# A change to a kernel

A Trainium2 kernel in raw Bass for eight cores. Each change is traced through the code before it is run; then its result is given, and at the end why.

## The inputs

From the reference program:

~~~python
kernel_name = 'mk_seq_postln_d1_jaxref_1024_c9778b'
def setup_inputs(seed: int = 0):
    np.random.seed(seed)
    _w = jnp.asarray
    def _L0_attn_setup():
        import jax, jax.numpy as jnp
        import numpy as np
        HEADS = 16
        DIM_HEAD = 64
        WINDOW = 128
        LOOK_BACKWARD = 1
        LOOK_FORWARD = 0
        THETA = 10000.0
        PAD_VALUE = -1
        def look_around(x, backward, forward, pad_value, axis):
            w = x.shape[axis]
            size = backward + forward + 1
            pads = [(0, 0)] * x.ndim
            pads[axis] = (backward, forward)
            p = jnp.pad(x, pads, constant_values=pad_value)
            segs = [jax.lax.slice_in_dim(p, s, s + w, axis=axis) for s in range(size)]
            return jnp.concatenate(segs, axis=axis + 1)
        def rotate_half(t):
            t1, t2 = jnp.split(t, 2, axis=-1)
            return jnp.concatenate([-t2, t1], axis=-1)
        key = jax.random.key(seed)
        k1, k2, k3 = jax.random.split(key, 3)
        dim = 1024
        x = jax.random.normal(k1, (4, 4096, dim), dtype=jnp.float32)
        W_qkv = jax.random.normal(k2, (dim, 3 * HEADS * DIM_HEAD), dtype=jnp.float32) * dim ** (-0.5)
        W_out = jax.random.normal(k3, (HEADS * DIM_HEAD, dim), dtype=jnp.float32) * (HEADS * DIM_HEAD) ** (-0.5)
        return {'x': x, 'W_qkv': W_qkv, 'W_out': W_out}
    _L0_attn_in = _L0_attn_setup()
    def _L0_ffn_setup():
        import jax, jax.numpy as jnp
        import numpy as np
        DIM = 1024
        HIDDEN = 3072
        SCALE = 1.0 / 127.0
        def _dequant(w_int, dtype):
            return w_int.astype(dtype) * jnp.asarray(SCALE, dtype)
        key = jax.random.key(seed)
        k_x, k_g, k_u, k_d = jax.random.split(key, 4)
        x = jax.random.normal(k_x, (4, 2048, DIM), dtype=jnp.float32)
        w_gate = jax.random.randint(k_g, (HIDDEN, DIM), -127, 128, dtype=jnp.int32)
        w_up = jax.random.randint(k_u, (HIDDEN, DIM), -127, 128, dtype=jnp.int32)
        w_down = jax.random.randint(k_d, (DIM, HIDDEN), -127, 128, dtype=jnp.int32)
        return {'x': x, 'w_gate': w_gate, 'w_up': w_up, 'w_down': w_down}
    _L0_ffn_in = _L0_ffn_setup()
    _d = {
        "L0_attn_x": _L0_attn_in["x"],
        "L0_attn_W_qkv": _L0_attn_in["W_qkv"],
        "L0_attn_W_out": _L0_attn_in["W_out"],
        "L0_ffn_w_gate": _L0_ffn_in["w_gate"],
        "L0_ffn_w_up": _L0_ffn_in["w_up"],
        "L0_ffn_w_down": _L0_ffn_in["w_down"],
    }
    _x0 = _d["L0_attn_x"]
    _d["L0_attn_x"] = jax.random.normal(jax.random.fold_in(jax.random.key(seed), 1), (16, 2048, 1024), dtype=_x0.dtype)
    del _x0
    return _d
~~~

## The kernel

This version passes the check below.

~~~python
import numpy as np
import ml_dtypes
import concourse.bass as bass
import concourse.mybir as mybir
from concourse.bass_utils import run_bass_kernel_spmd
from contextlib import ExitStack
F32 = mybir.dt.float32
F16 = mybir.dt.float16
BF16 = mybir.dt.bfloat16
I32 = mybir.dt.int32
AF = mybir.ActivationFunctionType
ALU = mybir.AluOpType
NCORES = 8
B, S, D = 16, 2048, 1024
H, DH, WS = 16, 64, 128
HID = 3072
SEQ_PER_CORE = B // NCORES
TOK = SEQ_PER_CORE * S
TILE = 512
NT = TOK // TILE
TPS = NT // SEQ_PER_CORE
WPT = TILE // WS
DC = D // 128
HC = HID // 128
NPAIR = 8
NQKV = 24
LEAD = 7
THETA = 10000.0
ESHIFT = 5.0
EPS = 1e-5
QKV_BANK = [0, 1, 2, 3] + [(4, 6, 7, 5)[i % 4] for i in range(20)]
D_BANK = [6, 7, 6, 7, 6, 7, 6, 7]
O_BANK = [[7, 6], [7, 6], [7, 6], [6, 7]]
def _host_tables():
    inv_freq = 1.0 / THETA ** (np.arange(0, DH, 2, dtype=np.float64) / DH)
    d_in_head = np.arange(128) % 64
    freq_p = inv_freq[d_in_head % 32]
    ang = np.arange(S, dtype=np.float64)[None, :] * freq_p[:, None]
    sign = np.where(d_in_head < 32, -1.0, 1.0)[:, None]
    cs = np.stack([np.cos(ang).reshape(128, TPS, TILE), (np.sin(ang) * sign).reshape(128, TPS, TILE)], axis=2)
    j = np.arange(128)[:, None]
    i = np.arange(128)[None, :]
    tabs = {
        "cs": np.ascontiguousarray(cs.transpose(1, 0, 2, 3).reshape(TPS, 128, 2 * TILE)).astype(np.float16),
        "mask": np.concatenate([(j >= i), (j <= i)], axis=1).astype(np.float16) * np.float16(65504.0),
        "id16": np.eye(128).astype(np.float16),
        "idbf": np.eye(128).astype(ml_dtypes.bfloat16),
    }
    consts = np.zeros((128, 8), dtype=np.float32)
    consts[:, 0] = -ESHIFT
    consts[:, 1] = 1.0 / 127.0
    consts[:, 2] = 1.0 / (127.0 * 127.0)
    consts[:, 3] = EPS
    consts[:, 4] = -0.5
    consts[:, 5] = DH ** (-0.5)
    tabs["consts"] = consts
    return tabs
def build_core_program():
    nc = bass.Bass("TRN2", target_bir_lowering=False)
    x_fm = nc.dram_tensor("x_fm", [SEQ_PER_CORE, D, S], F32, kind="ExternalInput").ap()
    x_tm = nc.dram_tensor("x_tm", [SEQ_PER_CORE, S, D], F32, kind="ExternalInput").ap()
    wqk_d = nc.dram_tensor("wqk_d", [16, 128, 1024], F32, kind="ExternalInput").ap()
    wv_d = nc.dram_tensor("wv_d", [8, 128, 1024], F32, kind="ExternalInput").ap()
    wo_d = nc.dram_tensor("wo_d", [8, 128, 1024], F32, kind="ExternalInput").ap()
    wgu_d = nc.dram_tensor("wgu_d", [HC, 128, 2048], I32, kind="ExternalInput").ap()
    wd_d = nc.dram_tensor("wd_d", [HC, 128, 1024], I32, kind="ExternalInput").ap()
    out_tm = nc.dram_tensor("out_tm", [SEQ_PER_CORE, S, D], F32, kind="ExternalOutput").ap()
    wqk_sc = nc.dram_tensor("wqk_sc", [16, 128, 1024], F16, kind="Internal").ap()
    wgu_sc = nc.dram_tensor("wgu_sc", [HC, 128, 2048], BF16, kind="Internal").ap()
    cst = {k: nc.inline_tensor(v, "c_" + k).ap() for k, v in _host_tables().items()}
    with ExitStack() as top:
        sb = lambda name, shape, dt: top.enter_context(nc.sbuf_tensor(name, shape, dt))
        consts = sb("consts", [128, 8], F32)
        mask = sb("mask", [128, 256], F16)
        id16 = sb("id16", [128, 128], F16)
        idbf = sb("idbf", [128, 128], BF16)
        cs = sb("cs", [128, 2 * TILE], F16)
        wv = sb("wv", [128, 8 * 1024], F16)
        wo = sb("wo", [128, 8 * 1024], F16)
        wd = sb("wd", [128, HC * 1024], BF16)
        gu = [sb(f"gu{i}", [128, 2048], BF16) for i in range(3)]
        qk = [sb(f"qk{i}", [128, 1024], F16) for i in range(3)]
        h_sb = sb("h_sb", [128, HC * TILE], BF16)
        x16 = sb("x16", [128, DC * TILE], F16)
        q_sb = sb("q_sb", [128, DC * TILE], F16)
        k_sb = sb("k_sb", [128, DC * 640], F16)
        vhat = sb("vhat", [128, 5 * 1040], F16)
        qraw = [sb(f"qraw{i}", [128, 1024], F16) for i in range(2)]
        rotb = [sb(f"rotb{i}", [128, 1024], F16) for i in range(2)]
        pt = [sb(f"pt{i}", [128, 1024], F16) for i in range(2)]
        attn_tm = sb("attn_tm", [128, 1024], F16)
        attn_fm = sb("attn_fm", [128, 1024], F16)
        xt = [sb(f"xt{i}", [128, 1024], F16) for i in range(2)]
        r1 = sb("r1", [128, 1024], F16)
        y_tm = sb("y_tm", [128, WPT * 1024], BF16)
        y_fm = sb("y_fm", [128, DC * TILE], BF16)
        r2 = [sb(f"r2_{i}", [128, 1024], F32) for i in range(2)]
        recb = sb("recb", [128, 8], F32)
        st1 = sb("st1", [128, 12], F32)
        ag1 = sb("ag1", [128, 2], F32)
        rs1 = sb("rs1", [128, 2], F32)
        st2 = sb("st2", [128, 12], F32)
        ag2 = sb("ag2", [128, 2], F32)
        rs2 = sb("rs2", [128, 2], F32)
        ps = lambda name, shape: top.enter_context(nc.psum_tensor(name, shape, F32))
        sc = ps("sc", [128, 2048])
        pvb = ps("pvb", [128, 1024])
        dn = ps("dn", [128, 1024])
        def bank(b):
            if b < 4:
                return sc[:, b * 512:(b + 1) * 512]
            if b < 6:
                return pvb[:, (b - 4) * 512:(b - 3) * 512]
            return dn[:, (b - 6) * 512:(b - 5) * 512]
        names = ["const", "tab", "ones", "x16", "wv", "wo", "wd0", "wd1", "qkc",
                 "qk_mm", "v_mm", "s_mm", "pv_mm", "t_mm", "o_mm", "ty_mm", "g_mm", "u_mm", "d_mm",
                 "qk_ev", "v_ev", "exp", "t_ev", "ty_ev", "silu", "ln1", "rstd1", "ln2", "rstd2",
                 "rope_c", "rope_s", "rope", "mask", "rec", "nrm", "r1", "bn1", "ag1", "y", "h",
                 "r2", "bn2", "ag2", "fin", "carry"]
        names += [f"{n}{i}" for n in ("gu_ld", "qk_ld", "qk1_ld") for i in range(3)]
        names += [f"{n}{i}" for n in ("rot", "xt_ld", "out_st") for i in range(2)]
        names += [f"q0_ld{i}" for i in range(16)]
        names += [f"gu_cv{i}" for i in range(12)]
        G = {n: top.enter_context(nc.semaphore("s_" + n)) for n in names}
        gu_ld = [G[f"gu_ld{i}"] for i in range(3)]
        qk_ld = [G[f"qk_ld{i}"] for i in range(3)]
        qk1_ld = [G[f"qk1_ld{i}"] for i in range(3)]
        rot = [G[f"rot{i}"] for i in range(2)]
        xt_ld = [G[f"xt_ld{i}"] for i in range(2)]
        out_st = [G[f"out_st{i}"] for i in range(2)]
        q0_ld = [G[f"q0_ld{i}"] for i in range(16)]
        a_sb = [pt[i].ap().bitcast(BF16)[:, 0:TILE] for i in range(2)]
        gu_cv = [G[f"gu_cv{i}"] for i in range(12)]
        h16 = h_sb.ap().bitcast(F16)
        q0_home = [h16[:, i * 1024:(i + 1) * 1024] for i in range(12)]
        q0_home += [gu[i // 2].ap().bitcast(F16)[:, (i % 2) * 1024:(i % 2 + 1) * 1024] for i in range(4)]
        k3 = k_sb.ap().rearrange("p (c n) -> p c n", c=DC)
        q3 = q_sb.ap().rearrange("p (c n) -> p c n", c=DC)
        y3 = y_fm.ap().rearrange("p (c n) -> p c n", c=DC)
        v4 = vhat.ap().rearrange("p (s h c) -> p s h c", s=5, h=H)
        pv3 = pvb.ap().rearrange("p (h c) -> p h c", h=8)
        tr16 = pvb.ap().bitcast(F16)[:, 0:1024]
        trbf = pvb.ap().bitcast(BF16)[:, 1024:2048]
        cosb = cs[:, 0:TILE].unsqueeze(1).broadcast_to([128, 2, TILE])
        sinb = cs[:, TILE:2 * TILE].unsqueeze(1).broadcast_to([128, 2, TILE])
        maskb = mask.ap().unsqueeze(1).broadcast_to([128, 4, 256])
        def rows_of(t, w):
            c0 = (t % TPS) * TILE + w * 128
            return t // TPS, c0, c0 + 128
        def on_tensor(e):
            def qkv(t, i):
                dst = bank(QKV_BANK[i])
                if i == 0:
                    e.wait_ge(G["x16"], 16 * 2 * (t + 1))
                if i == 5 and t:
                    e.wait_ge(G["r1"], 8 * (t - 1) + 7)
                if i == 6 and t:
                    e.wait_ge(G["r1"], 8 * (t - 1) + 8)
                if i >= 8:
                    if i - 4 < 16:
                        e.wait_ge(G["qk_ev"], 16 * t + i - 3)
                    else:
                        e.wait_ge(G["v_ev"], 8 * t + i - 19)
                if i < 16:
                    if t == 0:
                        wt = q0_home[i]
                        e.wait_ge(q0_ld[i], 16)
                    else:
                        n = 16 * (t - 1) + i
                        wt = qk[n % 3]
                        if t == 1:
                            e.wait_ge(qk1_ld[n % 3], 16 * (n // 3 + 1))
                        else:
                            e.wait_ge(qk_ld[n % 3], 16 * len(range(n % 3, n + 1, 3)) - 16 * len(range(n % 3, 16, 3)))
                    for dc in range(DC):
                        mm = e.matmul(out=dst, lhsT=wt[:, dc * 128:(dc + 1) * 128],
                                      rhs=x16[:, dc * TILE:(dc + 1) * TILE],
                                      start=(dc == 0), stop=(dc == DC - 1))
                    mm.then_inc(G["qk_mm"], 1)
                else:
                    w, half = (i - 16) // 2, i % 2
                    if t == 0 and i == 16:
                        e.wait_ge(G["wv"], 16 * 8)
                    for dc in range(DC):
                        mm = e.matmul(out=dst, lhsT=x16[:, dc * TILE + w * 128:dc * TILE + (w + 1) * 128],
                                      rhs=wv[:, dc * 1024 + half * 512:dc * 1024 + (half + 1) * 512],
                                      start=(dc == 0), stop=(dc == DC - 1))
                    mm.then_inc(G["v_mm"], 1)
            def scores(t, u):
                w, g = u // 4, u % 4
                sb0 = (u % 2) * 1024
                if u < 2 and t:
                    e.wait_ge(G["h"], 24 * t - 1 + u)
                for pp in range(2):
                    c = 2 * g + pp
                    for blk in range(2):
                        if blk == 0 and w == 0 and t % TPS == 0:
                            continue
                        for sub in range(2):
                            o0 = sb0 + sub * 512 + pp * 256 + blk * 128
                            k0 = c * 640 + (w + blk) * 128
                            q0 = c * TILE + w * 128
                            mm = e.matmul(out=sc[:, o0:o0 + 128],
                                          lhsT=k_sb[sub * 64:sub * 64 + 64, k0:k0 + 128],
                                          rhs=q_sb[sub * 64:sub * 64 + 64, q0:q0 + 128],
                                          start=True, stop=True)
                mm.then_inc(G["s_mm"], 1)
            def pv(t, p):
                e.wait_ge(G["mask"], 16 * t + 2 * p + 2)
                for u in (2 * p, 2 * p + 1):
                    w, g = u // 4, u % 4
                    for hh in range(4):
                        hd = 4 * g + hh
                        pc = (hh % 2) * 512 + (hh // 2) * 256
                        o0 = (u % 2) * 512 + hh * 128
                        for blk in range(2):
                            only = w == 0 and t % TPS == 0
                            if blk == 0 and only:
                                continue
                            mm = e.matmul(out=pvb[:, o0:o0 + 65],
                                          lhsT=pt[u % 2][:, pc + blk * 128:pc + (blk + 1) * 128],
                                          rhs=v4[:, w + blk, hd, :],
                                          start=(blk == 0 or only), stop=(blk == 1))
                mm.then_inc(G["pv_mm"], 1)
            def down(t, p, c0, c1):
                w, half = p // 2, p % 2
                if p == 0 and c0 == 0:
                    e.wait_ge(G["h"], 24 * (t + 1) - 4)
                    if t == 0:
                        e.wait_ge(G["wd0"], 16 * 12)
                        e.wait_ge(G["wd1"], 16 * 12)
                if p == 0 and c0 <= HC - 4 < c1:
                    late = True
                else:
                    late = False
                for hc in range(c0, c1):
                    if late and hc == HC - 4:
                        e.wait_ge(G["h"], 24 * (t + 1))
                    mm = e.matmul(out=bank(D_BANK[p]),
                                  lhsT=h_sb[:, hc * TILE + w * 128:hc * TILE + (w + 1) * 128],
                                  rhs=wd[:, hc * 1024 + half * 512:hc * 1024 + (half + 1) * 512],
                                  start=(hc == 0), stop=(hc == HC - 1))
                if c1 == HC:
                    mm.then_inc(G["d_mm"], 1)
            def d_bank_free(t, p):
                if t == NT:
                    if p >= 2:
                        e.wait_ge(G["r2"], 8 * (t - 1) + p - 1)
                    return
                if p == 2:
                    e.wait_ge(G["r2"], 8 * (t - 1) + 1)
                elif p >= 3:
                    e.wait_ge(G["r1"], 8 * t + {3: 1, 4: 2, 5: 3, 6: 4, 7: 5}[p])
            def transp(t, w):
                e.wait_ge(G["nrm"], 8 * t + 2 * w + 2)
                for dc in range(DC):
                    mm = e.transpose(out=tr16[:, dc * 128:(dc + 1) * 128],
                                     in_=attn_tm[:, dc * 128:(dc + 1) * 128], identity=id16[:])
                mm.then_inc(G["t_mm"], 1)
            def outp(t, w):
                e.wait_ge(G["t_ev"], 4 * t + w + 1)
                if t == 0 and w == 0:
                    e.wait_ge(G["wo"], 16 * 8)
                for half in range(2):
                    if t:
                        if w < 3:
                            e.wait_ge(G["r2"], 8 * (t - 1) + 2 * w + 2 + half)
                        elif half == 0:
                            e.wait_ge(G["r1"], 8 * t + 6)
                        else:
                            e.wait_ge(G["r2"], 8 * (t - 1) + 8)
                    elif w:
                        e.wait_ge(G["r1"], 8 * t + 2 * w - 1 + half if w < 3 else 8 * t + 6 - half)
                    for f in range(DC):
                        mm = e.matmul(out=bank(O_BANK[w][half]), lhsT=attn_fm[:, f * 128:(f + 1) * 128],
                                      rhs=wo[:, f * 1024 + half * 512:f * 1024 + (half + 1) * 512],
                                      start=(f == 0), stop=(f == DC - 1))
                    mm.then_inc(G["o_mm"], 1)
            def y_transp(t, w):
                e.wait_ge(G["y"], 4 * t + w + 1)
                for dc in range(DC):
                    mm = e.transpose(out=trbf[:, dc * 128:(dc + 1) * 128],
                                     in_=y_tm[:, w * 1024 + dc * 128:w * 1024 + (dc + 1) * 128],
                                     identity=idbf[:])
                mm.then_inc(G["ty_mm"], 1)
            def gate_up(t, hc):
                n = 24 * t + hc
                b0 = 2 * (hc % 2)
                if hc == 0:
                    e.wait_ge(G["ty_ev"], 4 * (t + 1))
                elif hc >= 2:
                    e.wait_ge(G["h"], n - 1)
                e.wait_ge(gu_ld[n % 3], 16 * (n // 3 + 1))
                for part in range(2):
                    for dc in range(DC):
                        mm = e.matmul(out=bank(b0 + part),
                                      lhsT=gu[n % 3][:, part * 1024 + dc * 128:part * 1024 + (dc + 1) * 128],
                                      rhs=y_fm[:, dc * TILE:(dc + 1) * TILE],
                                      start=(dc == 0), stop=(dc == DC - 1))
                    mm.then_inc(G["g_mm"] if part == 0 else G["u_mm"], 1)
            e.wait_ge(G["const"], 16 * 4)
            for i in range(NQKV):
                qkv(0, i)
            for t in range(NT + 1):
                prev = t - 1
                if t == NT:
                    for p in range(NPAIR):
                        d_bank_free(t, p)
                        down(prev, p, 0, HC)
                    break
                e.wait_ge(G["v_ev"], 8 * (t + 1))
                e.wait_ge(G["rope"], 8 * (t + 1))
                for p in range(NPAIR):
                    if p:
                        if p >= 3 and p % 2 == 1:
                            e.wait_ge(G["t_ev"], 4 * t + (p - 3) // 2 + 1)
                        elif p >= 4:
                            e.wait_ge(G["ty_ev"], 4 * t + (p - 4) // 2 + 1)
                        pv(t, p - 1)
                    scores(t, 2 * p)
                    if p == 0:
                        if t:
                            down(prev, 0, 0, HC // 2)
                        scores(t, 1)
                        if t:
                            down(prev, 0, HC // 2, HC)
                        continue
                    scores(t, 2 * p + 1)
                    if p % 2 == 0:
                        w = (p - 2) // 2
                        if t:
                            d_bank_free(t, p)
                            down(prev, p, 0, HC // 2)
                        transp(t, w)
                        if t:
                            down(prev, p, HC // 2, HC)
                        outp(t, w)
                    else:
                        if t:
                            d_bank_free(t, p)
                            down(prev, p, 0, HC)
                        if p >= 3:
                            y_transp(t, (p - 3) // 2)
                e.wait_ge(G["ty_ev"], 4 * t + 3)
                pv(t, 7)
                nxt = t + 1 < NT
                if nxt:
                    qkv(t + 1, 0)
                    qkv(t + 1, 1)
                transp(t, 3)
                if nxt:
                    qkv(t + 1, 2)
                outp(t, 3)
                if nxt:
                    qkv(t + 1, 3)
                    qkv(t + 1, 4)
                    qkv(t + 1, 5)
                y_transp(t, 3)
                if nxt:
                    qkv(t + 1, 6)
                for hc in range(HC):
                    gate_up(t, hc)
                    if nxt and LEAD + hc < NQKV:
                        qkv(t + 1, LEAD + hc)
        def on_scalar(e):
            def qkv_out(t, i):
                src = bank(QKV_BANK[i])
                if i < 16:
                    j = i // 2
                    e.wait_ge(G["qk_mm"], 16 * t + i + 1)
                    if i % 2 == 0 and 8 * t + j >= 2:
                        e.wait_ge(G["rope"], 8 * t + j - 1)
                    e.copy(out=qraw[j % 2][:, (i % 2) * 512:(i % 2 + 1) * 512], in_=src).then_inc(G["qk_ev"], 1)
                else:
                    w, half = (i - 16) // 2, i % 2
                    if t == 0 and i == 16:
                        e.wait_ge(G["ones"], 1)
                    e.wait_ge(G["v_mm"], 8 * t + i - 15)
                    e.copy(out=v4[:, 1 + w, 8 * half:8 * half + 8, 0:64],
                           in_=src.rearrange("p (h c) -> p h c", h=8)).then_inc(G["v_ev"], 1)
            def exp(t, u):
                sb0 = (u % 2) * 1024
                e.wait_ge(G["s_mm"], 16 * t + u + 1)
                if u < 4 and t % TPS == 0:
                    e.activation(out=pt[u % 2].ap().rearrange("p (x c) -> p x c", c=256)[:, :, 128:256],
                                 in_=sc[:, sb0:sb0 + 1024].rearrange("p (x c) -> p x c", c=256)[:, :, 128:256],
                                 func=AF.Exp, bias=consts[:, 0:1],
                                 scale=consts[:, 5:6]).then_inc(G["exp"], 1)
                else:
                    e.activation(out=pt[u % 2][:], in_=sc[:, sb0:sb0 + 1024], func=AF.Exp,
                                 bias=consts[:, 0:1], scale=consts[:, 5:6]).then_inc(G["exp"], 1)
            def t_out(t, w):
                e.wait_ge(G["t_mm"], 4 * t + w + 1)
                e.copy(out=attn_fm[:], in_=tr16).then_inc(G["t_ev"], 1)
            def ty_out(t, w):
                e.wait_ge(G["ty_mm"], 4 * t + w + 1)
                e.copy(out=y3[:, :, w * 128:(w + 1) * 128],
                       in_=trbf.rearrange("p (c n) -> p c n", c=DC)).then_inc(G["ty_ev"], 1)
            def rstd_1(t, w):
                n = 4 * t + w
                e.wait_ge(G["ag1"], n + 1)
                e.activation(out=rs1[:, 0:1], in_=ag1[:, 1:2], func=AF.Ln,
                             bias=consts[:, 3:4]).then_inc(G["ln1"], 1)
                e.wait_ge(G["ln1"], n + 1)
                e.activation(out=rs1[:, 1:2], in_=rs1[:, 0:1], func=AF.Exp,
                             scale=consts[:, 4:5]).then_inc(G["rstd1"], 1)
            def rstd_2(t, w):
                n = 4 * t + w
                e.wait_ge(G["ag2"], n + 1)
                e.activation(out=rs2[:, 0:1], in_=ag2[:, 1:2], func=AF.Ln,
                             bias=consts[:, 3:4]).then_inc(G["ln2"], 1)
                e.wait_ge(G["ln2"], n + 1)
                e.activation(out=rs2[:, 1:2], in_=rs2[:, 0:1], func=AF.Exp,
                             scale=consts[:, 4:5]).then_inc(G["rstd2"], 1)
            def silu(t, hc):
                n = 24 * t + hc
                e.wait_ge(G["g_mm"], n + 1)
                if n >= 2:
                    e.wait_ge(G["h"], n - 1)
                e.activation(out=a_sb[hc % 2], in_=bank(2 * (hc % 2)), func=AF.Silu,
                             scale=consts[:, 1:2]).then_inc(G["silu"], 1)
            e.wait_ge(G["const"], 16 * 4)
            for i in range(NQKV):
                qkv_out(0, i)
            for t in range(NT):
                nxt = t + 1 < NT
                for p in range(NPAIR):
                    exp(t, 2 * p)
                    exp(t, 2 * p + 1)
                    if p % 2 == 0 and p >= 2:
                        if t:
                            rstd_2(t - 1, (p - 2) // 2)
                        t_out(t, (p - 2) // 2)
                    elif p >= 3:
                        rstd_1(t, (p - 3) // 2)
                        ty_out(t, (p - 3) // 2)
                if nxt:
                    qkv_out(t + 1, 0)
                if t:
                    rstd_2(t - 1, 3)
                if nxt:
                    qkv_out(t + 1, 1)
                t_out(t, 3)
                if nxt:
                    qkv_out(t + 1, 2)
                    qkv_out(t + 1, 3)
                rstd_1(t, 3)
                if nxt:
                    qkv_out(t + 1, 4)
                    qkv_out(t + 1, 5)
                ty_out(t, 3)
                if nxt:
                    qkv_out(t + 1, 6)
                for hc in range(HC):
                    silu(t, hc)
                    if nxt and LEAD + hc < NQKV:
                        qkv_out(t + 1, LEAD + hc)
            for w in range(WPT):
                rstd_2(NT - 1, w)
        def on_vector(e):
            def rope_dst(j):
                if j < 4:
                    return k3[:, 2 * j:2 * j + 2, 128:640]
                return q3[:, 2 * j - 8:2 * j - 6, :]
            def rope_cos(t, j):
                if j == 0:
                    e.wait_ge(G["tab"], 16 * (t + 1))
                e.wait_ge(G["qk_ev"], 16 * t + 2 * j + 2)
                e.tensor_tensor(out=rope_dst(j), in0=qraw[j % 2].ap().rearrange("p (c n) -> p c n", c=2),
                                in1=cosb, op=ALU.mult).then_inc(G["rope_c"], 1)
            def rope_sin(t, j):
                n = 8 * t + j
                rb = rotb[j % 2].ap().rearrange("p (c n) -> p c n", c=2)
                e.wait_ge(rot[j % 2], 64 * (n // 2 + 1))
                e.tensor_tensor(out=rb, in0=rb, in1=sinb, op=ALU.mult).then_inc(G["rope_s"], 1)
                e.wait_ge(G["rope_s"], n + 1)
                e.tensor_tensor(out=rope_dst(j), in0=rope_dst(j), in1=rb, op=ALU.add).then_inc(G["rope"], 1)
            def mask_p(t, u):
                e.wait_ge(G["exp"], 16 * t + u + 1)
                p3 = pt[u % 2].ap().rearrange("p (x c) -> p x c", c=256)
                if u < 4 and t % TPS == 0:
                    e.tensor_tensor(out=p3[:, :, 128:256], in0=p3[:, :, 128:256], in1=maskb[:, :, 128:256],
                                    op=ALU.min).then_inc(G["mask"], 1)
                else:
                    e.tensor_tensor(out=p3, in0=p3, in1=maskb, op=ALU.min).then_inc(G["mask"], 1)
            def norm_p(t, p):
                n = 8 * t + p
                e.wait_ge(G["pv_mm"], n + 1)
                e.reciprocal(out=recb.ap().unsqueeze(2), in_=pv3[:, :, 64:65]).then_inc(G["rec"], 1)
                e.wait_ge(G["rec"], n + 1)
                half = p % 2
                e.tensor_tensor(out=attn_tm[:, half * 512:(half + 1) * 512].rearrange("p (h c) -> p h c", h=8),
                                in0=pv3[:, :, 0:64], in1=recb.ap().unsqueeze(2).broadcast_to([128, 8, 64]),
                                op=ALU.mult).then_inc(G["nrm"], 1)
            def res_1(t, w, half):
                n = 4 * t + w
                if half == 0:
                    e.wait_ge(xt_ld[n % 2], 16 * (n // 2 + 1))
                hs = slice(half * 512, (half + 1) * 512)
                e.wait_ge(G["o_mm"], 2 * n + half + 1)
                e.tensor_tensor(out=r1[:, hs], in0=bank(O_BANK[w][half]), in1=xt[n % 2][:, hs],
                                op=ALU.add).then_inc(G["r1"], 1)
                e.wait_ge(G["r1"], 2 * n + half + 1)
                e.bn_stats(out=st1[:, 6 * half:6 * half + 6], in_=r1[:, hs]).then_inc(G["bn1"], 1)
                if half == 1:
                    e.wait_ge(G["bn1"], 2 * n + 2)
                    e.bn_aggr(out=ag1[:], in_=st1[:]).then_inc(G["ag1"], 1)
            def y_norm(t, w):
                n = 4 * t + w
                e.wait_ge(G["rstd1"], n + 1)
                e.tensor_scalar(out=y_tm[:, w * 1024:(w + 1) * 1024], in0=r1[:], scalar1=ag1[:, 0:1],
                                scalar2=rs1[:, 1:2], op0=ALU.subtract, op1=ALU.mult).then_inc(G["y"], 1)
            def res_2(t, p):
                w, half = p // 2, p % 2
                n = 4 * t + w
                hs = slice(half * 512, (half + 1) * 512)
                if half == 0 and n >= 2:
                    e.wait_ge(out_st[n % 2], 16 * (n // 2))
                e.wait_ge(G["d_mm"], 8 * t + p + 1)
                e.scalar_tensor_tensor(out=r2[n % 2][:, hs], in0=bank(D_BANK[p]), scalar=consts[:, 2:3],
                                       in1=y_tm[:, w * 1024 + half * 512:w * 1024 + (half + 1) * 512],
                                       op0=ALU.mult, op1=ALU.add).then_inc(G["r2"], 1)
                e.wait_ge(G["r2"], 8 * t + p + 1)
                e.bn_stats(out=st2[:, 6 * half:6 * half + 6], in_=r2[n % 2][:, hs]).then_inc(G["bn2"], 1)
                if half == 1:
                    e.wait_ge(G["bn2"], 2 * n + 2)
                    e.bn_aggr(out=ag2[:], in_=st2[:]).then_inc(G["ag2"], 1)
            def final(t, w):
                n = 4 * t + w
                e.wait_ge(G["rstd2"], n + 1)
                e.tensor_scalar(out=r2[n % 2][:], in0=r2[n % 2][:], scalar1=ag2[:, 0:1],
                                scalar2=rs2[:, 1:2], op0=ALU.subtract, op1=ALU.mult).then_inc(G["fin"], 1)
            def h_mul(t, hc):
                n = 24 * t + hc
                e.wait_ge(G["silu"], n + 1)
                e.wait_ge(G["u_mm"], n + 1)
                e.tensor_tensor(out=h_sb[:, hc * TILE:(hc + 1) * TILE], in0=a_sb[hc % 2],
                                in1=bank(2 * (hc % 2) + 1), op=ALU.mult).then_inc(G["h"], 1)
            for j in range(8):
                rope_cos(0, j)
                rope_sin(0, j)
            for t in range(NT):
                nxt = t + 1 < NT
                for p in range(NPAIR):
                    if p >= 3 and p % 2 == 1:
                        res_1(t, (p - 3) // 2, 1)
                    if p:
                        norm_p(t, p - 1)
                    mask_p(t, 2 * p)
                    mask_p(t, 2 * p + 1)
                    if p == 4 and (t + 1) % TPS:
                        e.tensor_copy(out=k3[:, :, 0:128], in_=k3[:, :, 512:640]).then_inc(G["carry"], 1)
                        e.tensor_copy(out=vhat[:, 0:1040], in_=vhat[:, 4160:5200]).then_inc(G["carry"], 1)
                    if p % 2 == 0 and p >= 2 and t:
                        final(t - 1, (p - 2) // 2)
                    if p >= 3 and p % 2 == 1:
                        y_norm(t, (p - 3) // 2)
                    if t:
                        res_2(t - 1, p)
                    if p % 2 == 0 and p >= 2:
                        res_1(t, (p - 2) // 2, 0)
                norm_p(t, 7)
                if nxt:
                    rope_cos(t + 1, 0)
                if t:
                    final(t - 1, 3)
                res_1(t, 3, 0)
                if nxt:
                    rope_sin(t + 1, 0)
                res_1(t, 3, 1)
                y_norm(t, 3)
                if nxt:
                    rope_cos(t + 1, 1)
                    rope_sin(t + 1, 1)
                for hc in range(HC):
                    h_mul(t, hc)
                    if not nxt:
                        continue
                    if hc == 0:
                        rope_cos(t + 1, 2)
                        rope_sin(t + 1, 2)
                    elif hc % 2 == 1 and hc <= 9:
                        rope_cos(t + 1, (hc + 5) // 2)
                    elif hc % 2 == 0 and hc <= 10:
                        rope_sin(t + 1, (hc + 4) // 2)
            for p in range(NPAIR):
                res_2(NT - 1, p)
                if p % 2 == 1:
                    final(NT - 1, p // 2)
        def on_gpsimd(e):
            def x16_load(t):
                s, c0 = t // TPS, (t % TPS) * TILE
                for k in range(2):
                    e.dma_start(out=x16.ap().rearrange("p (c n) -> p c n", c=DC)[:, 4 * k:4 * k + 4, :],
                                in_=x_fm[s, 512 * k:512 * (k + 1), c0:c0 + TILE].rearrange(
                                    "(c p) n -> p c n", p=128)).then_inc(G["x16"], 16)
            def xt_load(n):
                s, a, b = rows_of(n // 4, n % 4)
                if n >= 2:
                    e.wait_ge(G["r1"], 2 * (n - 1))
                e.dma_start(out=xt[n % 2][:], in_=x_tm[s, a:b, :]).then_inc(xt_ld[n % 2], 16)
            def gu_conv(hc):
                e.dma_start(out=wgu_sc[hc], in_=wgu_d[hc]).then_inc(gu_cv[hc // 2], 16)
            def qk_first(i):
                if i >= 3:
                    e.wait_ge(G["qk_mm"], 16 + i - 2)
                e.dma_start(out=qk[i % 3][:], in_=wqk_d[i]).then_inc(qk1_ld[i % 3], 16)
            e.memset(vhat[:], 1.0).then_inc(G["ones"], 1)
            x16_load(0)
            for i in range(16):
                e.dma_start(out=q0_home[i], in_=wqk_d[i]).then_inc(q0_ld[i], 16)
            for dc in range(DC):
                e.dma_start(out=wv[:, dc * 1024:(dc + 1) * 1024], in_=wv_d[dc]).then_inc(G["wv"], 16)
            xt_load(0)
            xt_load(1)
            for dc in range(DC):
                e.dma_start(out=wo[:, dc * 1024:(dc + 1) * 1024], in_=wo_d[dc]).then_inc(G["wo"], 16)
            for i in range(3):
                qk_first(i)
            for hc in range(6):
                gu_conv(hc)
            e.wait_ge(G["v_mm"], 8)
            x16_load(1)
            for hc in range(6, 9):
                gu_conv(hc)
            xt_load(2)
            for hc in range(9, 12):
                gu_conv(hc)
            xt_load(3)
            for i in range(3, 16):
                if i - 3 < 12:
                    gu_conv(12 + i - 3)
                qk_first(i)
            for hc in range(HC):
                e.dma_start(out=wd[:, hc * 1024:(hc + 1) * 1024],
                            in_=wd_d[hc]).then_inc(G["wd0"] if hc < 12 else G["wd1"], 16)
            for i in range(16):
                e.dma_start(out=wqk_sc[i], in_=wqk_d[i]).then_inc(G["qkc"], 16)
            for t in range(1, NT):
                if t + 1 < NT:
                    e.wait_ge(G["v_mm"], 8 * (t + 1))
                    x16_load(t + 1)
                for w in range(WPT):
                    xt_load(4 * t + w)
        def on_sync(e):
            def rotate(t, j):
                e.wait_ge(G["qk_ev"], 16 * t + 2 * j + 2)
                for r0 in (0, 64):
                    e.dma_start(out=rotb[j % 2][r0:r0 + 32, :],
                                in_=qraw[j % 2][r0 + 32:r0 + 64, :]).then_inc(rot[j % 2], 16)
                    e.dma_start(out=rotb[j % 2][r0 + 32:r0 + 64, :],
                                in_=qraw[j % 2][r0:r0 + 32, :]).then_inc(rot[j % 2], 16)
            def tab_load(t):
                if t:
                    e.wait_ge(G["rope"], 8 * t)
                e.dma_start(out=cs[:], in_=cst["cs"][t % TPS]).then_inc(G["tab"], 16)
            def gu_load(n):
                if n >= HC * NT:
                    return
                if n >= 3:
                    e.wait_ge(G["u_mm"], n - 2)
                else:
                    e.wait_ge(G["qk_mm"], 16)
                if n < HC and n % 2 == 0:
                    e.wait_ge(gu_cv[n // 2], 16 * 2)
                e.dma_start(out=gu[n % 3][:], in_=wgu_sc[n % HC]).then_inc(gu_ld[n % 3], 16)
            def qk_load(n):
                if n < 16 or n >= 16 * (NT - 1):
                    return
                if n == 16:
                    e.wait_ge(G["qkc"], 16 * 16)
                e.wait_ge(G["qk_mm"], 16 + n - 2)
                e.dma_start(out=qk[n % 3][:], in_=wqk_sc[n % 16]).then_inc(qk_ld[n % 3], 16)
            def store(t, w):
                n = 4 * t + w
                s, a, b = rows_of(t, w)
                e.wait_ge(G["fin"], n + 1)
                e.dma_start(out=out_tm[s, a:b, :], in_=r2[n % 2][:]).then_inc(out_st[n % 2], 16)
            e.dma_start(out=consts[:], in_=cst["consts"]).then_inc(G["const"], 16)
            e.dma_start(out=mask[:], in_=cst["mask"]).then_inc(G["const"], 16)
            e.dma_start(out=id16[:], in_=cst["id16"]).then_inc(G["const"], 16)
            e.dma_start(out=idbf[:], in_=cst["idbf"]).then_inc(G["const"], 16)
            tab_load(0)
            for j in range(8):
                rotate(0, j)
            for t in range(NT):
                nxt = t + 1 < NT
                if nxt:
                    tab_load(t + 1)
                if t == 0:
                    for n in range(3):
                        gu_load(n)
                if t:
                    for w in range(WPT):
                        store(t - 1, w)
                if nxt:
                    for i in range(LEAD):
                        if i % 2 == 1:
                            rotate(t + 1, i // 2)
                        qk_load(16 * t + i + 3)
                for hc in range(HC):
                    gu_load(24 * t + hc + 3)
                    i = LEAD + hc
                    if nxt and i < 16:
                        if i % 2 == 1:
                            rotate(t + 1, i // 2)
                        qk_load(16 * t + i + 3)
            for w in range(WPT):
                store(NT - 1, w)
            e.wait_ge(out_st[0], 16 * 2 * NT)
            e.wait_ge(out_st[1], 16 * 2 * NT)
        with nc.Block("layer") as blk:
            blk.tensor(on_tensor)
            blk.scalar(on_scalar)
            blk.vector(on_vector)
            blk.gpsimd(on_gpsimd)
            blk.sync(on_sync)
        nc.all_engine_barrier()
    return nc
_NC_CACHE = {}
def _get_program():
    if "nc" not in _NC_CACHE:
        _NC_CACHE["nc"] = build_core_program()
    return _NC_CACHE["nc"]
def stage_weights(L0_attn_W_qkv, L0_attn_W_out, L0_ffn_w_gate, L0_ffn_w_up,
                  L0_ffn_w_down):
    w_qkv = np.asarray(L0_attn_W_qkv, dtype=np.float32)
    w_out = np.asarray(L0_attn_W_out, dtype=np.float32)
    wg = np.asarray(L0_ffn_w_gate, dtype=np.int32)
    wu = np.asarray(L0_ffn_w_up, dtype=np.int32)
    wd = np.asarray(L0_ffn_w_down, dtype=np.int32)
    by_col = lambda a, n: a.reshape(8, 128, n, 128).transpose(2, 1, 0, 3).reshape(n, 128, 1024)
    wqk = np.concatenate([by_col(w_qkv[:, 1024:2048], 8), by_col(w_qkv[:, 0:1024], 8)], axis=0)
    wgu = np.concatenate([by_col(wg.T, HC), by_col(wu.T, HC)], axis=2)
    return {"wqk_d": np.ascontiguousarray(wqk),
            "wv_d": np.ascontiguousarray(w_qkv[:, 2048:3072].reshape(8, 128, 1024)),
            "wo_d": np.ascontiguousarray(w_out.reshape(8, 128, 1024)),
            "wgu_d": np.ascontiguousarray(wgu),
            "wd_d": np.ascontiguousarray(wd.T.reshape(HC, 128, 1024))}
def kernel(L0_attn_x, L0_attn_W_qkv, L0_attn_W_out, L0_ffn_w_gate, L0_ffn_w_up,
           L0_ffn_w_down):
    x = np.ascontiguousarray(np.asarray(L0_attn_x, dtype=np.float32))
    wmap = stage_weights(L0_attn_W_qkv, L0_attn_W_out, L0_ffn_w_gate,
                         L0_ffn_w_up, L0_ffn_w_down)
    nc = _get_program()
    in_maps = []
    for c in range(NCORES):
        xc = x[c * SEQ_PER_CORE:(c + 1) * SEQ_PER_CORE]
        m = {"x_fm": np.ascontiguousarray(xc.transpose(0, 2, 1)), "x_tm": np.ascontiguousarray(xc)}
        m.update(wmap)
        in_maps.append(m)
    res = run_bass_kernel_spmd(nc, in_maps, core_ids=list(range(NCORES)))
    out = np.empty((B, S, D), dtype=np.float32)
    for c in range(NCORES):
        out[c * SEQ_PER_CORE:(c + 1) * SEQ_PER_CORE] = res.results[c]["out_tm"]
    return out
if __name__ == "__main__":
    nc = build_core_program()
    print("built ok, n_inst =", nc.n_instructions())
~~~

## The check

Each version is built for the chip and then run in the instruction-level simulator with its race detector on. The run must end, and the outputs must be finite and agree with the reference within bounds. A version can fail by a data race, a semaphore race, a deadlock, NaN or inf, wrong values, a read of memory that it has not written, or a refusal by the build. The simulator fills memory that was never written with NaN and refuses most reads of bytes that still belong to an earlier tile. The race detector takes semaphore waits and drains, with what follows from them, as order. Queue order serves between TensorE's matmuls and transposes, except in the row-tile case below; on another engine it does not order a compute instruction's write after an earlier compute instruction's read, whatever the distance. It also counts as data races, when nothing orders them, two engines on one PSUM bank and 32-partition quadrant, reads included; two matmuls from different row tiles of one tiling mode into one bank and quadrant; and two Pool instructions in which different Q7 cores both read or both write the same 16 partitions, the cores being counted from each operand's start partition. A wait on an engine's compute instruction covers its earlier compute instructions. Most reads of SBUF or PSUM bytes last written under another tensor's name are refused, padding included.

## Change 1, to the kernel above

~~~diff
--- before.py
+++ after.py
@@ -112,15 +112,15 @@
             if b < 6:
                 return pvb[:, (b - 4) * 512:(b - 3) * 512]
             return dn[:, (b - 6) * 512:(b - 5) * 512]
-        names = ["const", "tab", "ones", "x16", "wv", "wo", "wd0", "wd1", "qkc",
+        names = ["const", "tab", "ones", "x16", "wv", "wo", "wd", "qkc",
                  "qk_mm", "v_mm", "s_mm", "pv_mm", "t_mm", "o_mm", "ty_mm", "g_mm", "u_mm", "d_mm",
                  "qk_ev", "v_ev", "exp", "t_ev", "ty_ev", "silu", "ln1", "rstd1", "ln2", "rstd2",
                  "rope_c", "rope_s", "rope", "mask", "rec", "nrm", "r1", "bn1", "ag1", "y", "h",
                  "r2", "bn2", "ag2", "fin", "carry"]
-        names += [f"{n}{i}" for n in ("gu_ld", "qk_ld", "qk1_ld") for i in range(3)]
+        names += [f"{n}{i}" for n in ("gu_ld", "gu0_ld", "qk_ld", "qk1_ld") for i in range(3)]
         names += [f"{n}{i}" for n in ("rot", "xt_ld", "out_st") for i in range(2)]
         names += [f"q0_ld{i}" for i in range(16)]
-        names += [f"gu_cv{i}" for i in range(12)]
+        names += [f"gu_cv{i}" for i in range(12)] + [f"g0_ld{i}" for i in range(12)]
         G = {n: top.enter_context(nc.semaphore("s_" + n)) for n in names}
         gu_ld = [G[f"gu_ld{i}"] for i in range(3)]
         qk_ld = [G[f"qk_ld{i}"] for i in range(3)]
@@ -130,10 +130,13 @@
         out_st = [G[f"out_st{i}"] for i in range(2)]
         q0_ld = [G[f"q0_ld{i}"] for i in range(16)]
         a_sb = [pt[i].ap().bitcast(BF16)[:, 0:TILE] for i in range(2)]
+        gu0_ld = [G[f"gu0_ld{i}"] for i in range(3)]
+        g0_ld = [G[f"g0_ld{i}"] for i in range(12)]
         gu_cv = [G[f"gu_cv{i}"] for i in range(12)]
         h16 = h_sb.ap().bitcast(F16)
         q0_home = [h16[:, i * 1024:(i + 1) * 1024] for i in range(12)]
         q0_home += [gu[i // 2].ap().bitcast(F16)[:, (i % 2) * 1024:(i % 2 + 1) * 1024] for i in range(4)]
+        g0_home = [wd[:, i * 2048:(i + 1) * 2048] for i in range(12)]
         k3 = k_sb.ap().rearrange("p (c n) -> p c n", c=DC)
         q3 = q_sb.ap().rearrange("p (c n) -> p c n", c=DC)
         y3 = y_fm.ap().rearrange("p (c n) -> p c n", c=DC)
@@ -168,10 +171,10 @@
                     else:
                         n = 16 * (t - 1) + i
                         wt = qk[n % 3]
-                        if t == 1:
+                        if t <= 2:
                             e.wait_ge(qk1_ld[n % 3], 16 * (n // 3 + 1))
                         else:
-                            e.wait_ge(qk_ld[n % 3], 16 * len(range(n % 3, n + 1, 3)) - 16 * len(range(n % 3, 16, 3)))
+                            e.wait_ge(qk_ld[n % 3], 16 * len(range(n % 3, n + 1, 3)) - 16 * len(range(n % 3, 32, 3)))
                     for dc in range(DC):
                         mm = e.matmul(out=dst, lhsT=wt[:, dc * 128:(dc + 1) * 128],
                                       rhs=x16[:, dc * TILE:(dc + 1) * TILE],
@@ -227,8 +230,7 @@
                 if p == 0 and c0 == 0:
                     e.wait_ge(G["h"], 24 * (t + 1) - 4)
                     if t == 0:
-                        e.wait_ge(G["wd0"], 16 * 12)
-                        e.wait_ge(G["wd1"], 16 * 12)
+                        e.wait_ge(G["wd"], 16 * HC)
                 if p == 0 and c0 <= HC - 4 < c1:
                     late = True
                 else:
@@ -290,11 +292,19 @@
                     e.wait_ge(G["ty_ev"], 4 * (t + 1))
                 elif hc >= 2:
                     e.wait_ge(G["h"], n - 1)
-                e.wait_ge(gu_ld[n % 3], 16 * (n // 3 + 1))
+                if n < 12:
+                    wt = g0_home[n]
+                    e.wait_ge(g0_ld[n], 16)
+                elif n < HC:
+                    wt = gu[n % 3]
+                    e.wait_ge(gu0_ld[n % 3], 16 * (n // 3 - 3))
+                else:
+                    wt = gu[n % 3]
+                    e.wait_ge(gu_ld[n % 3], 16 * (n // 3 - 7))
                 for part in range(2):
                     for dc in range(DC):
                         mm = e.matmul(out=bank(b0 + part),
-                                      lhsT=gu[n % 3][:, part * 1024 + dc * 128:part * 1024 + (dc + 1) * 128],
+                                      lhsT=wt[:, part * 1024 + dc * 128:part * 1024 + (dc + 1) * 128],
                                       rhs=y_fm[:, dc * TILE:(dc + 1) * TILE],
                                       start=(dc == 0), stop=(dc == DC - 1))
                     mm.then_inc(G["g_mm"] if part == 0 else G["u_mm"], 1)
@@ -601,10 +611,18 @@
                 e.dma_start(out=xt[n % 2][:], in_=x_tm[s, a:b, :]).then_inc(xt_ld[n % 2], 16)
             def gu_conv(hc):
                 e.dma_start(out=wgu_sc[hc], in_=wgu_d[hc]).then_inc(gu_cv[hc // 2], 16)
-            def qk_first(i):
-                if i >= 3:
-                    e.wait_ge(G["qk_mm"], 16 + i - 2)
-                e.dma_start(out=qk[i % 3][:], in_=wqk_d[i]).then_inc(qk1_ld[i % 3], 16)
+            def qk_first(t, i):
+                n = 16 * (t - 1) + i
+                if n >= 3:
+                    e.wait_ge(G["qk_mm"], 16 + n - 2)
+                e.dma_start(out=qk[n % 3][:], in_=wqk_d[i]).then_inc(qk1_ld[n % 3], 16)
+            def gu_first(n):
+                if n >= 15:
+                    e.wait_ge(G["u_mm"], n - 2)
+                e.dma_start(out=gu[n % 3][:], in_=wgu_d[n]).then_inc(gu0_ld[n % 3], 16)
+            def wd_load(i):
+                e.wait_ge(G["u_mm"], i // 2 + 1)
+                e.dma_start(out=wd[:, i * 1024:(i + 1) * 1024], in_=wd_d[i]).then_inc(G["wd"], 16)
             e.memset(vhat[:], 1.0).then_inc(G["ones"], 1)
             x16_load(0)
             for i in range(16):
@@ -616,32 +634,56 @@
             for dc in range(DC):
                 e.dma_start(out=wo[:, dc * 1024:(dc + 1) * 1024], in_=wo_d[dc]).then_inc(G["wo"], 16)
             for i in range(3):
-                qk_first(i)
-            for hc in range(6):
-                gu_conv(hc)
+                qk_first(1, i)
+            for hc in range(4):
+                e.dma_start(out=g0_home[hc], in_=wgu_d[hc]).then_inc(g0_ld[hc], 16)
             e.wait_ge(G["v_mm"], 8)
             x16_load(1)
-            for hc in range(6, 9):
-                gu_conv(hc)
+            for hc in range(4, 8):
+                e.dma_start(out=g0_home[hc], in_=wgu_d[hc]).then_inc(g0_ld[hc], 16)
             xt_load(2)
-            for hc in range(9, 12):
-                gu_conv(hc)
+            for hc in range(8, 12):
+                e.dma_start(out=g0_home[hc], in_=wgu_d[hc]).then_inc(g0_ld[hc], 16)
             xt_load(3)
-            for i in range(3, 16):
-                if i - 3 < 12:
-                    gu_conv(12 + i - 3)
-                qk_first(i)
-            for hc in range(HC):
-                e.dma_start(out=wd[:, hc * 1024:(hc + 1) * 1024],
-                            in_=wd_d[hc]).then_inc(G["wd0"] if hc < 12 else G["wd1"], 16)
-            for i in range(16):
-                e.dma_start(out=wqk_sc[i], in_=wqk_d[i]).then_inc(G["qkc"], 16)
+            for n in range(12, 15):
+                gu_first(n)
+            for i in range(3, 8):
+                qk_first(1, i)
+            for hc in range(12):
+                wd_load(2 * hc)
+                if 8 + hc < 16:
+                    qk_first(1, 8 + hc)
+                wd_load(2 * hc + 1)
+            for n in range(15, HC):
+                gu_first(n)
             for t in range(1, NT):
+                xt_load(4 * t)
+                xt_load(4 * t + 1)
+                if t == 1:
+                    for p in range(NPAIR):
+                        e.wait_ge(G["s_mm"], 16 + 2 * p + 1)
+                        for hc in range(3 * p, 3 * p + 3):
+                            gu_conv(hc)
+                        if p in (5, 7):
+                            xt_load(4 + (p - 1) // 2)
+                    e.wait_ge(G["v_mm"], 16)
+                    x16_load(2)
+                    for i in range(16):
+                        qk_first(2, i)
+                    continue
                 if t + 1 < NT:
                     e.wait_ge(G["v_mm"], 8 * (t + 1))
                     x16_load(t + 1)
-                for w in range(WPT):
-                    xt_load(4 * t + w)
+                if t == 2:
+                    for i in range(16):
+                        e.wait_ge(G["s_mm"], 32 + i + 1)
+                        e.dma_start(out=wqk_sc[i], in_=wqk_d[i]).then_inc(G["qkc"], 16)
+                        if i == 10:
+                            xt_load(10)
+                    xt_load(11)
+                    continue
+                xt_load(4 * t + 2)
+                xt_load(4 * t + 3)
         def on_sync(e):
             def rotate(t, j):
                 e.wait_ge(G["qk_ev"], 16 * t + 2 * j + 2)
@@ -655,19 +697,16 @@
                     e.wait_ge(G["rope"], 8 * t)
                 e.dma_start(out=cs[:], in_=cst["cs"][t % TPS]).then_inc(G["tab"], 16)
             def gu_load(n):
-                if n >= HC * NT:
+                if n < HC or n >= HC * NT:
                     return
-                if n >= 3:
-                    e.wait_ge(G["u_mm"], n - 2)
-                else:
-                    e.wait_ge(G["qk_mm"], 16)
-                if n < HC and n % 2 == 0:
-                    e.wait_ge(gu_cv[n // 2], 16 * 2)
+                e.wait_ge(G["u_mm"], n - 2)
+                if n < 2 * HC and n % 2 == 0:
+                    e.wait_ge(gu_cv[(n - HC) // 2], 16 * 2)
                 e.dma_start(out=gu[n % 3][:], in_=wgu_sc[n % HC]).then_inc(gu_ld[n % 3], 16)
             def qk_load(n):
-                if n < 16 or n >= 16 * (NT - 1):
+                if n < 32 or n >= 16 * (NT - 1):
                     return
-                if n == 16:
+                if n == 32:
                     e.wait_ge(G["qkc"], 16 * 16)
                 e.wait_ge(G["qk_mm"], 16 + n - 2)
                 e.dma_start(out=qk[n % 3][:], in_=wqk_sc[n % 16]).then_inc(qk_ld[n % 3], 16)
@@ -687,11 +726,11 @@
                 nxt = t + 1 < NT
                 if nxt:
                     tab_load(t + 1)
-                if t == 0:
-                    for n in range(3):
-                        gu_load(n)
                 if t:
                     for w in range(WPT):
+                        if t == 2 and w == 3:
+                            for n in range(32, 35):
+                                qk_load(n)
                         store(t - 1, w)
                 if nxt:
                     for i in range(LEAD):
@@ -704,7 +743,8 @@
                     if nxt and i < 16:
                         if i % 2 == 1:
                             rotate(t + 1, i // 2)
-                        qk_load(16 * t + i + 3)
+                        if t > 1:
+                            qk_load(16 * t + i + 3)
             for w in range(WPT):
                 store(NT - 1, w)
             e.wait_ge(out_st[0], 16 * 2 * NT)
~~~

### Trace

1. The diff in order.
 - `names`: `wd0`/`wd1` become `wd`; `gu0_ld0..2` and `g0_ld0..11` are added.
 - `g0_home`: twelve 2048-column slices of `wd`.
 - `qkv`: `t <= 2` waits on `qk1_ld`, and the later offset counts up to 32.
 - `down`: one wait on `wd`.
 - `gate_up`: weights come from `g0_home`, from `gu` under `gu0_ld`, or from `gu` under `gu_ld`.
 - `on_gpsimd`: `qk_first(t, i)`, `gu_first`, `wd_load`, and a new issue order for x16, xt, gu_conv and wqk_sc.
 - `on_sync`: `gu_load` starts at n=24, `qk_load` at n=32; loads 32..34 move before `store(1,3)`.

2. Build matters. Semaphores: 45 + 9 + 6 + 16 + 12 = 88 before, and 44 + 12 + 6 + 16 + 24 = 102 now, against the 256 on the core, of which some are reserved. No SBUF tensor is added. `g0_home[11]` ends at column 24576 = HC*1024. The new loads cast I32 to BF16 and are issued on `gpsimd`; the skill's DMA page ties casts to that path. They are legal.

3. First feed-forward, n=0..11. `g0_ld[n]` gets one load and `gate_up` waits 16. `wd` has no earlier user, so the twelve loads need no wait. Are they overwritten too early? `wd_load(i)` writes columns i*1024, inside home i//2, after `u_mm` >= i//2+1. For i=0, value 1 is the last matmul of `gate_up(0,0)`; for i=23, value 12 is that of `gate_up(0,11)`. PE waited on the g0 load first, so the DMA write after DMA write is ordered too.

4. `down(0,0,...)` waits `wd` >= 16*24 = 384. Exactly 24 loads increment it, so only the full total satisfies the wait.

5. `gu_first(12..14)` has no wait of its own, and q0_home 12..15 lie in gu[0] and gu[1]. Can they overwrite weights still in use? The Pool queue passed `e.wait_ge(G["v_mm"], 8)` first, which is `qkv(0,23)`, later on PE than every `qkv(0,i)` with i<16. Those matmuls waited on `q0_ld`, so the older DMA writes are complete. The removed sync wait `qk_mm >= 16` is thereby replaced.

6. `gu_first(15)` waits `u_mm` >= 13, so `gate_up(0,12)` is done; n=23 waits 21, so 20 is done. The `gu0_ld` values 16*(n//3-3) are 16 for 12, 13 and 14, 32 for 15, and 64 for 23, with four loads per slot. For n=24, `gu_ld` is 16*(8-7)=16, and for n=27 it is 32. `gu_load(24)` waits `u_mm` >= 22, the end of `gate_up(0,21)`, the last user of gu[0].

7. QK weights. `qk_first(2,0)` has n=16, slot 1, and waits `qk_mm` >= 30: matmul group n=13 is done. PE waits `qk1_ld[1]` >= 16*6, and loads 1,4,7,10,13,16 number six. n=31 waits 45, so n=28 is done. At n=32, slot 2: range(2,33,3) has 11 members and range(2,32,3) has 10, so the wait is 16, the first `qk_ld[2]` load. At n=33: 12-11=1. At n=34: 12-11=1. At n=111, slot 0: 38-11=27, and loads 33..111 in steps of 3 number 27.

8. Pool order in t=0 against PE. After `xt_load(3)` (`r1`>=4, reached at p=5) come gu 12..14, then `qk_first(1,3..7)` waiting on `qk_mm` 17..21. PE runs `qkv(1,0..6)` before `gate_up(0,0)`; load 6 needs 20, which is `qkv(1,3)`. In the loop, `wd_load(2*hc)` needs `gate_up(0,hc)`, which on PE follows `qkv(1,6+hc)`. Load 6+hc was issued at loop trip hc-2, or before the loop. At hc=7, `qk_first(1,15)` waits 29, already reached. Then gu_first(15) needs only u_mm 13, and gate_up 12..14 already have their weights. No cycle.

9. Does `gu_load(24)`, called in sync's t=0 at hc=21, block itself? It waits `gu_cv[0]` >= 32, fed by conversions behind `s_mm` >= 17 = `scores(1,0)`. By then `rotate(1,7)` has been issued (i=15, hc=8), so `rope` can reach 16. `gu_load(26)` needs `gu_conv(3)`, behind `s_mm` >= 19 = `scores(1,2)`, which needs `down(0,0,...)` with its waits on `h` and `wd`, `pv(1,0)` and masks, and no later load from sync. Sync then reaches `store(0,0)`, first needed by `res_2(0,4)` at t=1, p=4. It closes.

10. Pool in t=1. `xt_load(4)` and `(5)` wait `r1` 6 and 8, both reached in t=0. `xt_load(6)` follows `s_mm` >= 27 (`scores(1,10)`, p=5) and `r1` >= 10 (p=3), and is needed at p=6. `xt_load(7)` follows `s_mm` >= 31 and `r1` >= 12, and is needed after p=7. Each `gu_cv[k]` gets exactly hc 2k and 2k+1. Then `x16_load(2)` waits `v_mm` >= 16, covering every x16 read of tile 1. `store(0,3)` needs `final(0,3)`, after `rope_cos(2,0)`, which needs `qkv(2,0)` and `qkv(2,1)`; their loads come from Pool and do not involve sync.

11. Pool in t=2. `xt_load(8)` and `(9)` wait 14 and 16, reached in t=1. `wqk_sc[i]` follows `s_mm` >= 33+i, up to 48 = `scores(2,15)`. `xt_load(10)` comes after 43 (`scores(2,10)`, p=5) with `r1` >= 18 (p=3), before its use at p=6. `xt_load(11)` waits 20 (p=5). `x16_load(3)` waited `v_mm` >= 24.

12. Sync in t=2: `qk_load(32)` waits `qkc` >= 256, so until p=7. Is a store held back that PE or Vector needs before `scores(2,15)`? `res_2(1,4)` needs `store(1,0)` and `res_2(1,6)` needs `store(1,1)`; both precede. Only `store(1,3)` is behind, and `final(1,3)` comes after `rope_cos(3,0)`, needing qkv(3,0) and (3,1), whose weights n=32,33 are loaded just before that store. `qk_load(34)` waits `qk_mm` >= 48, all of tile 2. The cycle that the old position would risk does not arise.

13. Loads not issued twice: for t=1 the LEAD loop asks n=19..25, below 32, and the hc loop is guarded by `t > 1`. At t=2 LEAD starts at 35, so 32..34 are issued once. DRAM reads of `wqk_sc` follow the full `qkc`; `wgu_sc` reads follow both increments of their `gu_cv`.

14. Forecast: every new access found an ordering and every new wait a reachable exact count. The riskiest access is `gu_first(12)` over the q0 weights in gu[0], closed by `e.wait_ge(G["v_mm"], 8)`. The riskiest wait is `qk_load(32)` before `store(1,3)`, closed in step 12. A pass is expected.

Verdict before the run: it passes the check (chance of passing: 91 in 100).

### Result

The version passed the check. It also gave the right result on a Trainium2 chip.

## Why change 1 passed

A near version deadlocked:

~~~text
DeadlockException: Deadlock detected!
simulate(): machine quiescent with 5 timeline(s) still parked — deadlock:
  Core 0: PE waits for SP, SP waits for PL, PL waits for PE.
  Core 0: PE is stuck at I-2284 (EventSemaphore, just before kernel.py:306): s_gu_ld1 (Sem145) is 48 and must be >= 64. SP I-14697 (DMACopy, kernel.py:705) would add 16, but comes 5 instructions after I-14692, where SP is stuck; 52 more instructions would add to it.
[cut]
~~~

From that version to this one:

~~~diff
--- before.py
+++ after.py
@@ -729,4 +729,7 @@
                 if t:
                     for w in range(WPT):
+                        if t == 2 and w == 3:
+                            for n in range(32, 35):
+                                qk_load(n)
                         store(t - 1, w)
                 if nxt:
@@ -741,5 +744,6 @@
                         if i % 2 == 1:
                             rotate(t + 1, i // 2)
-                        qk_load(16 * t + i + 3)
+                        if t > 1:
+                            qk_load(16 * t + i + 3)
             for w in range(WPT):
                 store(NT - 1, w)
~~~

The fragile point is the sync queue, where tile 3's weight loads share one in-order stream with the gate/up loads. `qk_load(32)` waits for `qkc` >= 256. Pool issues those 16 `wqk_sc` copies only behind `s_mm` 33 to 48, that is, during `scores(2,0)` to `scores(2,15)`, which PE reaches after all of tile 1's `gate_up`.

The near version had no `if t > 1:`, so at t=1, hc=6 (i=13) sync called `qk_load(32)`. `gu_load(34)`, called at hc=7, lay behind it. `gate_up(1,10)` has n=34 and waits `gu_ld[1]` >= 16*(11-7) = 64, which matches the message: 48, must be >= 64. Five instructions separate I-14692 from I-14697: the `qk_mm` wait, the DMA, then `gu_load(34)`'s `u_mm` wait, `gu_cv` wait and DMA. Thus PE waits for SP, SP for Pool and Pool for PE.

Here `if t > 1:` removes those calls, and 32..34 are issued at t=2 before `store(1,3)`. The earlier stores still go first, and `final(1,3)` follows `rope_cos(3,0)`, which needs weights 32 and 33. Placing the three loads after that store would close another cycle (not run). The rule comes from the code: a wait blocks everything later on its queue. The message confirms the cycle.

The trace in hindsight. The forecast was right. Step 12 decided it: `qkc` completes only at p=7 of tile 2, stores 0 to 2 go ahead, and weights 32 and 33 are loaded before `store(1,3)`. Step 13 reads `t > 1` as a guard against issuing loads twice; that holds, but the trace does not spell out the `gu_load(34)` cycle the guard prevents, and step 12 mentions only a risk in the "old position". The pass settles the reachability doubts of steps 8 to 10 for this program, and the near run shows that the queue position matters.

To carry over. When a load's source is now produced later by another queue, find the first call of that load on its in-order queue, and check that nothing behind its wait is needed, directly or through other engines, by the engine that the producer itself waits for before that engine reaches the point the producer waits for.
